# A change to a kernel

A Trainium2 kernel in Tile for eight cores. Each change is traced through the code before it is run; then its result is given, and at the end why.

## The inputs

From the reference program:

~~~python
kernel_name = 'mk_xattn_ffn_d2_seqx_r4_cc5652'
~~~

The reference program's inputs, by name, type and shape, before any split over the cores:

~~~text
x: bfloat16 [8, 512, 256]
ctx_1024: bfloat16 [8, 64, 256]
mask_Bx1x1xS2_ff0: bfloat16 [8, 1, 1, 64]
L0_xattn_wq: bfloat16 [256, 256]
L0_xattn_bq: bfloat16 [256]
L0_xattn_wk: bfloat16 [256, 256]
L0_xattn_bk: bfloat16 [256]
L0_xattn_wv: bfloat16 [256, 256]
L0_xattn_bv: bfloat16 [256]
L0_xattn_wo: bfloat16 [256, 256]
L0_xattn_bo: bfloat16 [256]
L0_ffn_w_router: bfloat16 [256]
L0_ffn_w_block: bfloat16 [256, 256]
L1_xattn_Wq: bfloat16 [256, 256]
L1_xattn_bq: bfloat16 [256]
L1_xattn_Wk: bfloat16 [256, 256]
L1_xattn_bk: bfloat16 [256]
L1_xattn_Wv: bfloat16 [256, 256]
L1_xattn_bv: bfloat16 [256]
L1_xattn_Wo: bfloat16 [256, 256]
L1_xattn_bo: bfloat16 [256]
L1_ffn_gate_w: bfloat16 [8, 256]
L1_ffn_gate_up_proj: bfloat16 [8, 2048, 256]
L1_ffn_down_proj: bfloat16 [8, 256, 1024]
~~~

## The kernel

This version passes the check below. Parts that the changes do not touch are left out, as marked.

~~~python
import contextlib
import numpy as np
import ml_dtypes
import concourse.bass as bass
from concourse import mybir
from concourse.dve_ops import TENSOR_TENSOR_REDUCE
from concourse.libnrt import CoreAddress, logical_to_physical_core_id
from concourse.replica_groups import get_dma_mask_from_physical
A = mybir.AluOpType
F = mybir.ActivationFunctionType
AX = mybir.AxisListType
f32 = mybir.dt.float32
f16 = mybir.dt.float16
# ... lines 14 to 36 left out
def kernel(tc, ins, outs):
# ... lines 38 to 42 left out
    with tc.tile_pool(name="wp", bufs=1) as wp, tc.tile_pool(name="sp", bufs=1) as sp, \
            tc.tile_pool(name="tp", bufs=2) as tp, contextlib.ExitStack() as front:
# ... lines 45 to 52 left out
        class InOrder:
            def __init__(self, eng):
                self.eng = eng
            def __getattr__(self, name):
                f = getattr(self.eng, name)
                return lambda *a, **k: seq(f(*a, **k))
        V, S, T, G = InOrder(nc.vector), InOrder(nc.scalar), InOrder(nc.tensor), InOrder(nc.gpsimd)
        def psS(dt=f32, n=1024):
            return ps.tile([128, n], dt, name="psS", tag="S", bufs=2)
        def psA(dt=f32, n=512):
            return ps.tile([128, n], dt, name="psA", tag="a", bufs=3)
        def psW(dt=f32, n=512):
            return ps.tile([128, n], dt, name="psW", tag="w", bufs=1)
        S.preload_act_table_set("natural_log_exp_and_others")
        xb = sp.tile([128, 4, 256], bf16, name="xb", tag="xh", bufs=3)
# ... lines 68 to 76 left out
        slots = {"L0_xattn_wk": (0, 0), "L0_xattn_wq": (0, 1), "L0_xattn_wv": (0, 2), "L0_xattn_wo": (0, 3), "L0_ffn_w_block": (1, 4),
                 "L1_xattn_Wk": (1, 0), "L1_xattn_Wq": (1, 1), "L1_xattn_Wv": (1, 2), "L1_xattn_Wo": (1, 3)}
        def load_w(name, eng):
            a, b = slots[name]
            t = wraw[a][:, b]
            eng.dma_start(out=t, in_=ins[name].rearrange("(a p) d -> p a d", p=128))
            return t
        def load_col(name, eng):
            t = wp.tile([128, 2], bf16, name="c_" + name)
            eng.dma_start(out=t[:], in_=ins[name].rearrange("(a p) -> p a", p=128))
            return t
        def load_row(name, eng):
            t = wp.tile([128, 256], bf16, name="r_" + name)
            eng.dma_start(out=t[:], in_=ins[name][:].unsqueeze(0).to_broadcast([128, 256]))
            return t
        wk0 = load_w("L0_xattn_wk", nc.scalar)
        wq0 = load_w("L0_xattn_wq", nc.scalar)
# ... lines 94 to 101 left out
        gur = sp.tile([128, 16, 256], bf16, name="gur", tag="pT", bufs=2)
        nc.sync.dma_start(out=gur[:], in_=ins["L1_ffn_gate_up_proj"].rearrange("e (a p) d -> p (e a) d", p=128))
        xr = sp.tile([128, 4, 256], f32, name="xr0", tag="xf", bufs=5)
        x1 = sp.tile([128, 4, 256], f32, name="x1", tag="xf", bufs=5)
        dnr = sp.tile([128, 2, 1024], bf16, name="dnr", tag="xf", bufs=5)
        nc.sync.dma_start(out=dnr[:], in_=ins["L1_ffn_down_proj"].rearrange("e (a p) d -> p (e a) d", p=128))
        wr = load_row("L0_ffn_w_router", nc.sync)
        wk1 = load_w("L1_xattn_Wk", nc.sync)
        bk1 = load_col("L1_xattn_bk", nc.sync)
        mk = sp.tile([128, 64], bf16, name="mk")
        nc.sync.dma_start(out=mk[:], in_=ins["mask_Bx1x1xS2_ff0"].rearrange("b o q k -> (b o q) k").to_broadcast([128, 64]))
        wv1 = load_w("L1_xattn_Wv", nc.sync)
        wo1 = load_w("L1_xattn_Wo", nc.sync)
        bv1 = load_col("L1_xattn_bv", nc.sync)
        bo1 = load_row("L1_xattn_bo", nc.sync)
        gw = sp.tile([8, 256], bf16, name="gw")
        nc.sync.dma_start(out=gw[:], in_=ins["L1_ffn_gate_w"][:, :])
        wb = load_w("L0_ffn_w_block", nc.sync)
        wq1 = load_w("L1_xattn_Wq", nc.sync)
        bq1 = load_col("L1_xattn_bq", nc.sync)
        iota = sp.tile([128, 1024], f16, name="iota")
        nc.sync.dma_start(out=iota[:], in_=iot[:, :].to_broadcast([128, 1024]))
        identb = ck[:, 0:128]
# ... lines 125 to 127 left out
        ones = ck2[:, 1024:1152]
        tri = ck2[:, 1152:1280]
        eps = sp.tile([128, 1], f32, name="eps")
        V.memset(eps[:], 1e-5)
        msb = []
        for L in range(2):
            msb.append([])
            for h in range(2):
                t = sp.tile([128, 2, 128], bf16, name="ms%d%d" % (L, h))
                G.memset(t[:], 0.0)
                if L:
                    G.memset(t[:, :, 64:67], 1.0)
                msb[-1].append(t)
        ident16 = sp.tile([128, 128], f16, name="ident16")
        ident32 = sp.tile([128, 128], f32, name="ident32")
        m2f = sp.tile([128, 2], f32, name="m2f")
        G.tensor_copy(ident16[:], identb)
        G.tensor_copy(m2f[:], m2[:, 0:32:16])
        def cols_f32(b, name):
            t = sp.tile([128, 2], f32, name=name)
            G.tensor_copy(t[:], b[:])
            return t
        def evac(eng, dst, src):
            if eng is S:
                S.copy(dst, src)
            else:
                eng.tensor_copy(dst, src)
        def transpose_w(w, o, eng, pt):
            for k in range(2):
                for a in range(2):
                    T.transpose(pt[:, k * 256 + a * 128:k * 256 + (a + 1) * 128], w[:, a, k * 128:(k + 1) * 128], identb)
            evac(eng, o.rearrange("p a d -> p (a d)"), pt[:])
        def k_mm(wkT, pk):
            for hh in range(2):
                for k in range(2):
                    T.matmul(pk[:, hh * 64:hh * 64 + 64], lhsT=wkT[:, k, hh * 128:(hh + 1) * 128], rhs=cT[:, k, 0, :], start=(k == 0), stop=(k == 1))
        def spread(kbd, hh, kt, eng):
            eng.tensor_tensor(kbd[:, hh], kt[:].unsqueeze(1).to_broadcast([128, 8, 64]), kmask.unsqueeze(2).to_broadcast([128, 8, 64]), op=A.mult)
        def prep_v(L, wvT, pv):
            for k in range(2):
                T.matmul(pv[:, 0:256], lhsT=cT[:, k].rearrange("p r c -> p (r c)"), rhs=wvT[:, k, :], start=(k == 0), stop=(k == 1))
            vbd = wp.tile([128, 8, 34], f16, name="vbd%d" % L)
            G.tensor_copy(vbd[:, :, 32:34], m2[:, 0:32:16].unsqueeze(1).to_broadcast([128, 8, 2]))
            for i in range(2):
                S.activation(vbd[:, :, i * 16:(i + 1) * 16], pv[:, 0:256].rearrange("p (j c) -> p j c", j=8)[:, :, i * 16:(i + 1) * 16], F.Copy, scale=m2f[:, i:i + 1])
            return vbd
        def prep_b(L, woT, bv, bo, pb):
            for k in range(2):
                T.matmul(pb[:, 0:256], lhsT=bv[:, k:k + 1].to_broadcast([128, 128]), rhs=woT[:, k, :], start=(k == 0), stop=False)
            T.matmul(pb[:, 0:256], lhsT=identb, rhs=bo[:], start=False, stop=True)
            bc = wp.tile([128, 256], f32, name="bc%d" % L)
# ... lines 179 to 188 stand in the diff
        def nbias(mv, rs, nb, a, b):
            V.scalar_tensor_tensor(nb[:, a:b], mv[:, a:b, 0], -1.0, rs[:, a:b], A.mult, A.mult)
        def ln_tiles(name):
            return (sp.tile([128, 4, 2], f32, name="mv" + name), sp.tile([128, 4], f32, name="rs" + name),
                    sp.tile([128, 4], f32, name="nb" + name))
        def apply(o, x, rs, nb, j, eng):
            if eng is S:
                S.activation(o[:, j, :], x[:, j, :], F.Identity, bias=nb[:, j:j + 1], scale=rs[:, j:j + 1])
            else:
                eng.tensor_scalar(o[:, j, :], x[:, j, :], rs[:, j:j + 1], nb[:, j:j + 1], A.mult, A.add)
        def to_T(xn, o, h, eng):
            pt = psA(f16, 512)
            for k in range(2):
                for i in range(2):
# ... lines 203 to 214 stand in the diff
                T.matmul(sc[:, hh * 512:(hh + 1) * 512], lhsT=qT[:, hh, j * 128:(j + 1) * 128], rhs=kbd[:, hh].rearrange("p h k -> p (h k)"), start=True, stop=(mrow is None))
                if mrow is not None:
                    T.matmul(sc[:, hh * 512:(hh + 1) * 512], lhsT=ones, rhs=mrow, start=False, stop=True)
# ... lines 218 to 228 stand in the diff
                o = sT[:, i * 256:(i + 1) * 256]
                T.matmul(o, lhsT=kbd[:, hh, 2 * i:2 * i + 2, :].rearrange("p h k -> p (h k)"), rhs=qT[:, hh, h * 256:(h + 1) * 256], start=True, stop=False)
                T.matmul(o, lhsT=indL[:, hh * 4 + i, :], rhs=mT[:, h * 256:(h + 1) * 256], start=False, stop=True)
            S.activation(pT[:, hh * 4:hh * 4 + 4, :].rearrange("p a c -> p (a c)"), sT[:], F.Exp)
        def pv_mm(pT, vbd, i):
            pc = psA()
            for jp in range(8):
                T.matmul(pc[:, jp * 34:(jp + 1) * 34], lhsT=pT[:, jp, i * 128:(i + 1) * 128], rhs=vbd[:, jp, :], start=True, stop=True)
            return pc[:, 0:272].rearrange("p (j c) -> p j c", j=8)
        def normalise(pcs, cn, h):
            rds = []
            for i in range(2):
                rds.append(tp.tile([128, 8, 2], f32, name="rdn"))
                V.reciprocal(rds[i][:], pcs[i][:, :, 32:34])
            for i in range(2):
                V.tensor_tensor(cn[:, 2 * h + i, :].rearrange("p (j s c) -> p j s c", j=8, s=2), pcs[i][:, :, 0:32].rearrange("p j (s c) -> p j s c", s=2), rds[i][:].unsqueeze(3).to_broadcast([128, 8, 2, 16]), op=A.mult)
        def o_mm(cT_, woT, h):
            po = psA()
            for i in range(2):
                for hh in range(2):
                    T.matmul(po[:, i * 256:(i + 1) * 256], lhsT=cT_[:, hh, (2 * h + i) * 128:(2 * h + i + 1) * 128], rhs=woT[:, hh, :], start=(hh == 0), stop=(hh == 1))
            return po
        def residual(xo, xres, po, h):
            V.tensor_tensor(xo[:, 2 * h:2 * h + 2, :].rearrange("p a d -> p (a d)"), po[:], xres[:, 2 * h:2 * h + 2, :].rearrange("p a d -> p (a d)"), op=A.add)
        xn0 = sp.tile([128, 4, 256], f16, name="xn0", tag="xh", bufs=3)
        xT0 = sp.tile([128, 2, 512], f16, name="xT0", tag="xT", bufs=2)
        mv, rs, nb = ln_tiles("a0")
        stats(xb, 0, mv)
        rstd(mv, rs, 0, 2)
        stats(xb, 1, mv)
        rstd(mv, rs, 2, 4)
        pt = psA(bf16, 512)
        for k in range(2):
            T.transpose(pt[:, k * 128:k * 128 + 64], cx[:, k * 128:(k + 1) * 128], identb[0:64, 0:64])
        cT = sp.tile([128, 2, 2, 64], bf16, name="cT")
        nbias(mv, rs, nb, 0, 2)
        V.tensor_copy(cT[:], pt[:].rearrange("p (k c) -> p k c", k=4)[:, 0:2, 0:64].unsqueeze(2).to_broadcast([128, 2, 2, 64]))
        apply(xn0, xb, rs, nb, 0, V)
# ... lines 267 to 276 stand in the diff
        for hh in (1, 0):
# ... lines 278 to 284 stand in the diff
        qT0 = sp.tile([128, 2, 512], f16, name="qT0", tag="qT", bufs=1)
        q_half(wq0T, xT0, qT0, bqf0, 0)
        q_half(wq0T, xT0, qT0, bqf0, 1)
        sc = [scores(qT0, kbd0, None, 0), scores(qT0, kbd0, None, 1)]
        rowmax(msb[0][0][:, 0, 0:16], sc[0])
        rowmax(msb[0][0][:, 1, 0:16], sc[1])
        G.tensor_copy(ident32[:], identb)
        transpose_w(wv0, wv0T, S, psW(bf16, 512))
        transpose_w(wo0, wo0T, S, psW(bf16, 512))
# ... lines 294 to 300 stand in the diff
        bc0 = prep_b(0, wo0T, bv0, bo0, psA())
        for j in range(4):
            G.tensor_tensor(xr[:, j, :], xb[:, j, :], bc0[:], op=A.add)
        mine = sp.tile([128, 4096], bf16, name="mine", tag="pT", bufs=2)
# ... lines 305 to 438 stand in the diff
        mr = sp.tile([128, 64], f32, name="mr")
        G.tensor_copy(mh[:, 0, :], mf[:])
        G.tensor_tensor(mr[:], mf[:], mh[:, 0, :], op=A.subtract)
        G.tensor_copy(mh[:, 1, :], mr[:])
        G.tensor_tensor(mh[:, 2, :], mr[:], mh[:, 1, :], op=A.subtract)
        def mask_rows(r0, name):
            m = sp.tile([128, 64], bf16, name=name)
            t = sp.tile([128, 3, 64], bf16, name=name + "t")
            for r in range(3):
                G.tensor_tensor(t[:, r, :], mh[:, r, :], identb[:, r0 + r:r0 + r + 1].to_broadcast([128, 64]), op=A.mult)
            G.tensor_tensor(m[:], t[:, 0, :], t[:, 1, :], op=A.add)
            G.tensor_tensor(m[:], m[:], t[:, 2, :], op=A.add)
            return m
        mrow = mask_rows(0, "mrow0")
        mr512 = sp.tile([128, 8, 64], bf16, name="mr512")
        G.tensor_copy(mr512[:], mrow[:].unsqueeze(1).to_broadcast([128, 8, 64]))
        mrow2 = mask_rows(64, "mrow2")
# ... lines 456 to 467 stand in the diff
        wo1T = wraw[1][:, 5]
        def gate_prep():
            pg = psW()
            for k in range(2):
                T.transpose(pg[:, k * 8:k * 8 + 8], gwc[:, k * 128:(k + 1) * 128], ident32[0:8, 0:8])
            S.copy(gtmp[:, :, 0:8], pg[:, 0:16].rearrange("p (k c) -> p k c", k=2))
            G.tensor_copy(gwT[:, :, 0:8], gtmp[:, :, 0:8])
            G.tensor_tensor(gwT[:, :, 8:16], gtmp[:, :, 0:8], gwT[:, :, 0:8], op=A.subtract)
            transpose_w(wo1, wo1T, S, psW(bf16, 512))
            pg = psW()
            for f in range(2):
                for k in range(2):
                    T.matmul(pg[:, f * 16:(f + 1) * 16], lhsT=wo1T[:, k, f * 128:(f + 1) * 128], rhs=gwT[:, k, :], start=(k == 0), stop=(k == 1))
            gt2 = sp.tile([128, 2, 16], f32, name="gt2")
            S.copy(gt2[:], pg[:, 0:32].rearrange("p (k c) -> p k c", k=2))
# ... lines 483 to 488 stand in the diff
            inc += cc.remote_dma_broadcast_einops(everd[:], mind[:], remote_sem=recv, repeat="R p f -> S p R f")
            cc.wait_inc(recv, inc, acquire=[every[:], everd[:]])
        xr1 = sp.tile([128, 4, 256], f32, name="xr1", tag="xf", bufs=5)
        x3 = sp.tile([128, 4, 256], f32, name="x3", tag="xf", bufs=5)
        xn2 = sp.tile([128, 4, 256], f16, name="xn2", tag="xh", bufs=3)
        xT2 = sp.tile([128, 2, 512], f16, name="xT2", tag="xT", bufs=2)
        hl = sp.tile([128, 2, 4, 256], f16, name="hl", tag="pT", bufs=2)
        mrow = mr512[:].rearrange("p h k -> p (h k)")
        def split_residual(j):
            G.tensor_tensor(xr1[:, j, :], x2[:, j, :], bc1[:], op=A.add)
            G.tensor_copy(hl[:, 0, j, :], xr1[:, j, :])
            G.tensor_tensor(hl[:, 1, j, :], xr1[:, j, :], hl[:, 0, j, :], op=A.subtract)
        merge(1)
        rstd(mv2, rs2, 0, 2)
        nbias(mv2, rs2, nb2, 0, 2)
        apply(xn2, x2, rs2, nb2, 1, S)
        apply(xn2, x2, rs2, nb2, 0, V)
        stats(x2, 1, mv2)
        rstd(mv2, rs2, 2, 4)
        to_T(xn2, xT2, 0, S)
        nbias(mv2, rs2, nb2, 2, 4)
        apply(xn2, x2, rs2, nb2, 3, S)
        apply(xn2, x2, rs2, nb2, 2, V)
        qT1 = sp.tile([128, 2, 512], f16, name="qT1", tag="qT", bufs=1)
        q_half(wq1, xT2, qT1, bqf1, 0)
        sc = [scores(qT1, kbd1, mrow, 0)]
        to_T(xn2, xT2, 1, V)
        q_half(wq1, xT2, qT1, bqf1, 1)
        sc.append(scores(qT1, kbd1, mrow, 1))
        mx = [sp.tile([128, 2, 16], f32, name="mx%d" % h) for h in range(2)]
        r1 = [sp.tile([128, 2, 16], f32, name="r1%d" % h) for h in range(2)]
        def split_max(h):
            ms = msb[1][h]
            G.tensor_copy(ms[:, :, 0:16], mx[h][:])
            G.tensor_tensor(r1[h][:], mx[h][:], ms[:, :, 0:16], op=A.subtract)
            G.tensor_copy(ms[:, :, 16:32], r1[h][:])
            G.tensor_tensor(ms[:, :, 32:48], r1[h][:], ms[:, :, 16:32], op=A.subtract)
        split_residual(0)
# ... lines 527 to 547 stand in the diff
            for k in range(2):
                for i in range(2):
                    T.transpose(pt[:, k * 256 + i * 128:k * 256 + (i + 1) * 128], hl[:, part, 2 * h + i, k * 128:(k + 1) * 128], ident16[:])
            evac(eng, xhl[h][:, part].rearrange("p k c -> p (k c)"), pt[:])
        exps(kbd1, qT1, ind1, mT1, pT1[1], 1, 0)
        residual_T(0, 0, V)
        exps(kbd1, qT1, ind1, mT1, pT1[1], 1, 1)
        residual_T(0, 1, V)
        cn1 = sp.tile([128, 4, 256], f16, name="cn1", tag="xh", bufs=3)
        cTx1 = sp.tile([128, 2, 512], f16, name="cTx1", tag="cTx", bufs=1)
        lg = sp.tile([128, 4, 8], f32, name="lg")
        top = sp.tile([128, 4, 8], f32, name="top")
        def gate(h):
            pl = psW()
            for i in range(2):
                j = 2 * h + i
                mm = [(xhl[h][:, part, k, i * 128:(i + 1) * 128], gwT[:, k, :]) for part in range(2) for k in range(2)]
                mm += [(cTx1[:, hh, j * 128:(j + 1) * 128], wgT[:, hh, :]) for hh in range(2)]
                for n, (l, r) in enumerate(mm):
                    T.matmul(pl[:, i * 16:(i + 1) * 16], lhsT=l, rhs=r, start=(n == 0), stop=(n == len(mm) - 1))
            V.tensor_reduce(lg[:, 2 * h:2 * h + 2, :], pl[:, 0:32].rearrange("p (a s e) -> p a e s", a=2, s=2), axis=AX.X, op=A.add)
            for j in (2 * h, 2 * h + 1):
                V.max(top[:, j, :], lg[:, j, :])
        pcs = [pv_mm(pT1[0], vbd1, 0), pv_mm(pT1[0], vbd1, 1)]
        normalise(pcs, cn1, 0)
        residual_T(1, 0, V)
        to_T(cn1, cTx1, 0, V)
        pcs = [pv_mm(pT1[1], vbd1, 0), pv_mm(pT1[1], vbd1, 1)]
        po0 = o_mm(cTx1, wo1, 0)
        normalise(pcs, cn1, 1)
        residual_T(1, 1, S)
        to_T(cn1, cTx1, 1, S)
        residual(x3, xr1, po0, 0)
        gate(0)
        mv3, rs3, nb3 = ln_tiles("g")
        gate(1)
        sl = sp.tile([128, 4, 8], f32, name="sl")
        slb = sp.tile([128, 4, 8], bf16, name="slb")
        e1 = sp.tile([128, 4, 8], f32, name="e1")
        V.tensor_tensor(slb[:], lg[:], top[:, :, 1:2].to_broadcast([128, 4, 8]), op=A.is_ge)
        po1 = o_mm(cTx1, wo1, 1)
        pr = psA()
        for j in range(4):
            T.matmul(pr[:, 32:40], lhsT=ones, rhs=slb[:, j, :], start=(j == 0), stop=(j == 3))
        T.matmul(pr[:, 0:32], lhsT=tri, rhs=slb[:].rearrange("p j e -> p (j e)"), start=True, stop=False)
        for j in range(3):
            T.matmul(pr[:, 8 * (j + 1):32], lhsT=ones, rhs=slb[:, j:j + 1, :].to_broadcast([128, 3 - j, 8]), start=False, stop=(j == 2))
        V.tensor_tensor(sl[:], lg[:], top[:, :, 1:2].to_broadcast([128, 4, 8]), op=A.is_ge)
        stats(x3, 0, mv3)
        rstd(mv3, rs3, 0, 2)
        ni = sp.tile([1, 8], mybir.dt.int32, name="ni")
        V.tensor_scalar(ni[:], pr[0:1, 32:40], 1.0, None, A.max)
        rl = sp.tile([128, 4, 8], f32, name="rl")
        V.scalar_tensor_tensor(rl[:], pr[:, 0:32].rearrange("p (j e) -> p j e", j=4), 1.0, sl[:], A.add, A.mult)
        cn8 = sp.tile([128, 8], f32, name="cn8")
        residual(x3, xr1, po1, 1)
        nbias(mv3, rs3, nb3, 0, 2)
        stats(x3, 1, mv3)
        V.tensor_copy(cn8[:], pr[:, 32:40])
        xn3h = sp.tile([128, 4, 256], bf16, name="xn3h", tag="xh", bufs=3)
        apply(xn3h, x3, rs3, nb3, 0, S)
        apply(xn3h, x3, rs3, nb3, 1, S)
        rstd(mv3, rs3, 2, 4)
        S.preload_act_table_set("silu_and_others")
        dd = sp.tile([128, 4], f32, name="dd")
        V.tensor_tensor(dd[:], top[:, :, 1], top[:, :, 0], op=A.subtract)
        nbias(mv3, rs3, nb3, 2, 4)
        apply(xn3h, x3, rs3, nb3, 2, V)
        apply(xn3h, x3, rs3, nb3, 3, V)
        V.tensor_tensor(dd[:], dd[:], rs3[:], op=A.mult)
# ... lines 618 to 626 left out
        V, S, T, G = nc.vector, nc.scalar, nc.tensor, nc.gpsimd
# ... lines 628 to 631 left out
        xg = [sp.tile([128, 2, 512], bf16, name="xg%d" % i, tag=t, bufs=1) for i, t in enumerate(("qT", "cTx"))]
        sgt = [sp.tile([128, 2, 512], bf16, name="sg%d" % i, tag="xT", bufs=2) for i in range(2)]
# ... lines 634 to 642 left out
        def gather(e, eng):
            for k in range(2):
                px = psY()
                for j in range(4):
                    seq(T.matmul(px[:].shape_from_register(sT[e]), lhsT=xn3h[:, j, k * 128:(k + 1) * 128], rhs=P[e % 2][:, j, :].shape_from_register(sT[e]), start=(j == 0), stop=(j == 3)))
                o = xg[e % 2][:, k, :]
                if eng is S:
                    seq(S.activation(o.shape_from_register(s1[e]), px[:].shape_from_register(s1[e]), F.Copy))
                else:
                    seq(V.tensor_copy(o.shape_from_register(sV[e]), px[:].shape_from_register(sV[e])))
        def gate_up(e, it):
            sg = sgt[it // 2 % 2][:, it % 2, :]
            pg = ps2.tile([128, 2, 512], f32, name="psG", tag="gu", bufs=3)
            for half in range(2):
                for k in range(2):
                    c0 = k * 2048 + half * 1024 + it * 128
                    seq(T.matmul(pg[:, half, :].shape_from_register(sT[e]), lhsT=every[:, e, c0:c0 + 128], rhs=xg[e % 2][:, k, :].shape_from_register(sT[e]), start=(k == 0), stop=(k == 1)))
            seq(S.activation(sg.shape_from_register(s1[e]), pg[:, 0, :].shape_from_register(s1[e]), F.Silu))
            seq(V.custom_op(TENSOR_TENSOR_REDUCE, out=actt[e % 2][:, it, :].shape_from_register(sV[e]), in0=pg[:, 1, :].shape_from_register(sV[e]), in1=sg.shape_from_register(sV[e]), s1=1.0))
        def down(e):
            for k in range(2):
                py = psY()
                for it in range(8):
                    seq(T.matmul(py[:].shape_from_register(sT[e]), lhsT=everd[:, e, it * 256 + k * 128:it * 256 + (k + 1) * 128], rhs=actt[e % 2][:, it, :].shape_from_register(sT[e]), start=(it == 0), stop=(it == 7)))
                seq(S.activation(yl[e % 2][:, k, :].shape_from_register(s1[e]), py[:].shape_from_register(s1[e]), F.Copy))
# ... lines 668 to 671 left out
        def offsets():
# ... lines 673 to 675 left out
            for i, d in enumerate((1, 2, 4)):
                a_, b_ = o2[:, i % 2, :], o2[:, (i + 1) % 2, :]
                seq(V.tensor_copy(b_[:, 0:d], a_[:, 0:d]))
                seq(V.tensor_tensor(b_[:, d:8], a_[:, d:8], a_[:, 0:8 - d], op=A.add))
# ... lines 680 to 685 left out
        def choices():
            seq(V.tensor_tensor(gk[:], rl[:], off.unsqueeze(1).to_broadcast([128, 4, 8]), op=A.add))
            seq(V.tensor_tensor(e1[:], lg[:], top[:, :, 0:1].to_broadcast([128, 4, 8]), op=A.is_ge))
            seq(V.tensor_tensor(g1[:], gk[:], e1[:], op=A.mult))
            seq(V.tensor_reduce(gs[:, 0, :], g1[:], axis=AX.X, op=A.add))
            seq(V.tensor_tensor(sl[:], sl[:], e1[:], op=A.subtract))
            seq(V.tensor_tensor(g1[:], gk[:], sl[:], op=A.mult))
            seq(V.tensor_reduce(gs[:, 1, :], g1[:], axis=AX.X, op=A.add))
            seq(S.activation(w2[:], dd[:], F.Tanh, scale=0.5))
            seq(V.tensor_scalar(w1[:], w2[:], -0.5, 0.5, A.mult, A.add))
            seq(V.tensor_scalar(w2[:], w2[:], 0.5, 0.5, A.mult, A.add))
        Pw = [sp.tile([128, 4, 512], f16, name="Pw%d" % i, tag="xf", bufs=5) for i in range(2)]
        PT = [sp.tile([128, 4, 512], f16, name="PT%d" % i, tag="xf", bufs=5) for i in range(2)]
        q1 = sp.tile([128, 512], f16, name="q1", tag="jk2")
        q2 = sp.tile([128, 512], f16, name="q2", tag="jk3")
        def combine_weights(i, j, eng):
            q = q1 if eng is V else q2
            w = Pw[i][:, j, :]
            io = iota[:, i * 512:(i + 1) * 512]
            return (lambda: seq(eng.tensor_scalar(q[:], io, gs[:, 0, j:j + 1], w1[:, j:j + 1], A.is_equal, A.mult)),
                    lambda: seq(eng.tensor_scalar(w, io, gs[:, 1, j:j + 1], w2[:, j:j + 1], A.is_equal, A.mult)),
                    lambda: seq(eng.tensor_tensor(w, q[:], w, op=A.add)))
        def combine_T(i, c):
            pt = psY(f16, 512)
# ... lines 710 to 747 left out
        for c in range(0, 8, 2):
            pt = psY(bf16, 512)
# ... lines 750 to 782 left out
~~~

## The check

Each version is built for the chip and then run in the instruction-level simulator with its race detector on. The run must end, and the outputs must be finite and agree with the reference within bounds. A version can fail by a data race, a semaphore race, a deadlock, NaN or inf, wrong values, a read of memory that it has not written, or a refusal by the build. The simulator fills memory that was never written with NaN and refuses most reads of bytes that still belong to an earlier tile. Tile gives a tile its slot at its first write; tiles of one tag take their slots in the order in which the code first writes them, while other ready work may be reordered; a deadlock over slots is found when the kernel is built. The race detector takes semaphore waits and drains, with what follows from them, as order. Queue order serves between TensorE's matmuls and transposes, except in the row-tile case below; on another engine it does not order a compute instruction's write after an earlier compute instruction's read, whatever the distance. It also counts as data races, when nothing orders them, two engines on one PSUM bank and 32-partition quadrant, reads included; two matmuls from different row tiles of one tiling mode into one bank and quadrant; and two Pool instructions in which different Q7 cores both read or both write the same 16 partitions, the cores being counted from each operand's start partition. A wait on an engine's compute instruction covers its earlier compute instructions. Most reads of SBUF or PSUM bytes last written under another tensor's name are refused, padding included.

## Change 1, to the kernel above

~~~diff
--- before.py
+++ after.py
@@ -179,10 +179,12 @@
             S.copy(bc[:], pb[:, 0:256])
             return bc
         def stats(x, h, mv):
+            sts = []
             for j in (2 * h, 2 * h + 1):
-                st = tp.tile([128, 6], f32, name="st", bufs=4)
-                V.bn_stats(st[:], x[:, j, :])
-                V.bn_aggr(mv[:, j, :], st[:])
+                sts.append(tp.tile([128, 6], f32, name="st", bufs=4))
+                V.bn_stats(sts[-1][:], x[:, j, :])
+            for i in range(2):
+                V.bn_aggr(mv[:, 2 * h + i, :], sts[i][:])
         def rstd(mv, rs, a, b):
             S.activation(rs[:, a:b], mv[:, a:b, 1], F.Ln, bias=eps[:])
             S.activation(rs[:, a:b], rs[:, a:b], F.Exp, scale=-0.5)
@@ -203,12 +205,12 @@
                     T.transpose(pt[:, k * 256 + i * 128:k * 256 + (i + 1) * 128], xn[:, 2 * h + i, k * 128:(k + 1) * 128], ident16[:])
             evac(eng, o[:, :, h * 256:(h + 1) * 256], pt[:].rearrange("p (k c) -> p k c", k=2))
         def q_half(wqT, xT, qT, bqf, h):
-            pq = psA()
+            pq = (psA(), psW() if h else psA())
             for hh in range(2):
                 for k in range(2):
-                    T.matmul(pq[:, hh * 256:(hh + 1) * 256], lhsT=wqT[:, k, hh * 128:(hh + 1) * 128], rhs=xT[:, k, h * 256:(h + 1) * 256], start=(k == 0), stop=(k == 1))
-            S.activation(qT[:, 0, h * 256:(h + 1) * 256], pq[:, 0:256], F.Identity, bias=bqf[:, 0:1])
-            V.tensor_scalar(qT[:, 1, h * 256:(h + 1) * 256], pq[:, 256:512], bqf[:, 1:2], None, A.add)
+                    T.matmul(pq[hh][:, 0:256], lhsT=wqT[:, k, hh * 128:(hh + 1) * 128], rhs=xT[:, k, h * 256:(h + 1) * 256], start=(k == 0), stop=(k == 1))
+            S.activation(qT[:, 0, h * 256:(h + 1) * 256], pq[0][:, 0:256], F.Identity, bias=bqf[:, 0:1])
+            V.tensor_scalar(qT[:, 1, h * 256:(h + 1) * 256], pq[1][:, 0:256], bqf[:, 1:2], None, A.add)
         def scores(qT, kbd, mrow, j):
             sc = psS()
             for hh in range(2):
@@ -218,11 +220,11 @@
             return sc
         def rowmax(o, sc):
             V.tensor_reduce(o, sc[:].rearrange("p (h k) -> p h k", h=16), axis=AX.X, op=A.max)
-        def max_T(ms, mT, h):
+        def max_T(ms, mT, h, eng):
             pm = psA(bf16, 512)
             for i in range(2):
                 T.transpose(pm[:, i * 128:(i + 1) * 128], ms[:, i, :], identb)
-            S.copy(mT[:, h * 256:(h + 1) * 256], pm[:, 0:256])
+            evac(eng, mT[:, h * 256:(h + 1) * 256], pm[:, 0:256])
         def exps(kbd, qT, indL, mT, pT, h, hh):
             sT = psS()
             for i in range(4):
@@ -267,10 +269,11 @@
         apply(xn0, xb, rs, nb, 1, V)
         wk0T, wq0T, wv0T, wo0T = (wtr[:, i] for i in range(4))
         transpose_w(wk0, wk0T, S, psA(bf16, 512))
+        transpose_w(wq0, wq0T, S, psW(bf16, 512))
         nbias(mv, rs, nb, 2, 4)
-        to_T(xn0, xT0, 0, S)
         pk = psA()
         k_mm(wk0T, pk)
+        to_T(xn0, xT0, 0, S)
         apply(xn0, xb, rs, nb, 2, V)
         kbd0 = wp.tile([128, 2, 8, 64], f16, name="kbd0")
         kts = [sp.tile([128, 64], f32, name="kt%d" % i) for i in range(4)]
@@ -278,7 +281,6 @@
             V.tensor_scalar(kts[hh][:], pk[:, hh * 64:hh * 64 + 64], bk0[:, hh:hh + 1], None, A.add)
         spread(kbd0, 1, kts[1], G)
         bqf0 = cols_f32(bq0, "bqf0")
-        transpose_w(wq0, wq0T, S, psW(bf16, 512))
         apply(xn0, xb, rs, nb, 3, V)
         spread(kbd0, 0, kts[0], V)
         to_T(xn0, xT0, 1, V)
@@ -294,7 +296,7 @@
         sc.append(scores(qT0, kbd0, None, 2))
         rowmax(msb[0][1][:, 0, 0:16], sc[2])
         mT0 = sp.tile([128, 512], bf16, name="mT0", tag="mT")
-        max_T(msb[0][0], mT0, 0)
+        max_T(msb[0][0], mT0, 0, S)
         sc.append(scores(qT0, kbd0, None, 3))
         rowmax(msb[0][1][:, 1, 0:16], sc[3])
         vbd0 = prep_v(0, wv0T, psA())
@@ -305,134 +307,46 @@
         mind = sp.tile([128, 2048], bf16, name="mind", tag="xf", bufs=5)
         every = sp.tile([128, 8, 4096], bf16, name="every", tag="every", bufs=1)
         everd = sp.tile([128, 8, 2048], bf16, name="everd")
-        def expert_T(n, eng):
-            pt = psW(bf16, 512)
-            if n < 8:
-                a, q = n // 4, n % 4
-                for i in range(4):
-                    T.transpose(pt[:, i * 128:(i + 1) * 128], gur[:, q * 4 + i, a * 128:(a + 1) * 128], identb)
-                evac(eng, mine[:, n * 512:(n + 1) * 512], pt[:])
+        def expert_T(n):
+            pt = psS(bf16, 2048)
+            if n < 4:
+                for q in (2 * n, 2 * n + 1):
+                    for i in range(4):
+                        T.transpose(pt[:, (q % 2) * 512 + i * 128:(q % 2) * 512 + (i + 1) * 128], gur[:, q % 4 * 4 + i, q // 4 * 128:(q // 4 + 1) * 128], identb)
+                S.copy(mine[:, n * 1024:(n + 1) * 1024], pt[:, 0:1024])
             else:
-                q = n - 8
-                for i in range(2):
-                    for a in range(2):
-                        T.transpose(pt[:, i * 256 + a * 128:i * 256 + (a + 1) * 128], dnr[:, a, (q * 2 + i) * 128:(q * 2 + i + 1) * 128], identb)
-                evac(eng, mind[:, q * 512:(q + 1) * 512], pt[:])
+                n -= 4
+                for q in (2 * n, 2 * n + 1):
+                    for i in range(2):
+                        for a in range(2):
+                            c0 = (q % 2) * 512 + i * 256 + a * 128
+                            T.transpose(pt[:, c0:c0 + 128], dnr[:, a, (q * 2 + i) * 128:(q * 2 + i + 1) * 128], identb)
+                S.copy(mind[:, n * 1024:(n + 1) * 1024], pt[:, 0:1024])
         pT0 = [sp.tile([128, 8, 256], f16, name="pT0%d" % h, tag="pTh", bufs=2) for h in range(2)]
         exps(kbd0, qT0, ind, mT0, pT0[0], 0, 0)
-        expert_T(0, V)
+        max_T(msb[0][1], mT0, 1, V)
         exps(kbd0, qT0, ind, mT0, pT0[0], 0, 1)
-        max_T(msb[0][1], mT0, 1)
-        expert_T(1, V)
+        kbd1 = wp.tile([128, 2, 8, 64], f16, name="kbd1")
+        pk = psW()
+        k_mm(wk1, pk)
+        for hh in range(2):
+            V.tensor_scalar(kts[2 + hh][:], pk[:, hh * 64:hh * 64 + 64], bk1[:, hh:hh + 1], None, A.add)
+        gst = sp.tile([8, 6], f32, name="gst")
+        gmv = sp.tile([8, 2], f32, name="gmv")
+        V.bn_stats(gst[:], gw[:])
+        V.bn_aggr(gmv[:], gst[:])
         exps(kbd0, qT0, ind, mT0, pT0[1], 1, 0)
-        expert_T(2, V)
         wst = sp.tile([128, 6], f32, name="wst")
         wmv = sp.tile([128, 2], f32, name="wmv")
         V.bn_stats(wst[:], wr[:])
         V.bn_aggr(wmv[:], wst[:])
         wrc = sp.tile([128, 256], f32, name="wrc")
+        spread(kbd1, 0, kts[2], G)
+        spread(kbd1, 1, kts[3], G)
         G.tensor_scalar(wrc[:], wr[:], wmv[:, 0:1], None, A.subtract)
         exps(kbd0, qT0, ind, mT0, pT0[1], 1, 1)
-        expert_T(3, V)
-        cn0 = sp.tile([128, 4, 256], f16, name="cn0", tag="xh", bufs=3)
-        cTx0 = sp.tile([128, 2, 512], f16, name="cTx0", tag="cTx", bufs=1)
-        pcs = [pv_mm(pT0[0], vbd0, 0), pv_mm(pT0[0], vbd0, 1)]
-        expert_T(4, V)
-        normalise(pcs, cn0, 0)
-        to_T(cn0, cTx0, 0, V)
-        expert_T(5, V)
-        pcs = [pv_mm(pT0[1], vbd0, 0), pv_mm(pT0[1], vbd0, 1)]
-        po0 = o_mm(cTx0, wo0T, 0)
-        normalise(pcs, cn0, 1)
-        to_T(cn0, cTx0, 1, S)
-        residual(x1, xr, po0, 0)
-        mv1, rs1, nb1 = ln_tiles("f")
-        stats(x1, 0, mv1)
-        rstd(mv1, rs1, 0, 2)
-        po1 = o_mm(cTx0, wo0T, 1)
-        raw = sp.tile([128, 4], f32, name="raw")
-        def router(j):
-            jk = tp.tile([128, 256], f32, name="jk", bufs=1)
-            V.scalar_tensor_tensor(jk[:], x1[:, j, :], 1.0, wrc[:], A.mult, A.mult, accum_out=raw[:, j:j + 1])
-        router(0)
-        router(1)
-        residual(x1, xr, po1, 1)
-        expert_T(6, S)
-        xn1h = sp.tile([128, 4, 256], f16, name="xn1h", tag="xh", bufs=3)
-        xT1 = sp.tile([128, 2, 512], f16, name="xT1", tag="xT", bufs=2)
-        v1 = sp.tile([128, 4, 256], f32, name="v1", tag="xf", bufs=5)
-        scr = sp.tile([128, 4], f32, name="scr")
-        nscr = sp.tile([128, 4], f32, name="nscr")
-        nbias(mv1, rs1, nb1, 0, 2)
-        V.tensor_tensor(scr[:, 0:2], raw[:, 0:2], rs1[:, 0:2], op=A.mult)
-        apply(xn1h, x1, rs1, nb1, 1, S)
-        apply(xn1h, x1, rs1, nb1, 0, V)
-        pbs = psA()
-        def spread_scores(h):
-            for j in (2 * h, 2 * h + 1):
-                T.transpose(pbs[:, j * 128:(j + 1) * 128], scr[:, j:j + 1].to_broadcast([128, 128]), ident32[:])
-        spread_scores(0)
-        stats(x1, 1, mv1)
-        expert_T(7, S)
-        rstd(mv1, rs1, 2, 4)
-        router(2)
-        router(3)
-        S.preload_act_table_set("gelu_apprx_tanh_and_others")
-        nbias(mv1, rs1, nb1, 2, 4)
-        V.tensor_tensor(scr[:, 2:4], raw[:, 2:4], rs1[:, 2:4], op=A.mult)
-        V.tensor_scalar(nscr[:], scr[:], -1.0, None, A.mult)
-        spread_scores(1)
-        apply(xn1h, x1, rs1, nb1, 2, V)
-        apply(xn1h, x1, rs1, nb1, 3, G)
-        for j in range(4):
-            G.tensor_tensor(v1[:, j, :], x1[:, j, :], xn1h[:, j, :], op=A.add)
-        to_T(xn1h, xT1, 0, S)
-        def block(h):
-            ph = psA()
-            for i in range(2):
-                j = h * 2 + i
-                for k in range(2):
-                    T.matmul(ph[:, i * 256:(i + 1) * 256], lhsT=xT1[:, k, j * 128:(j + 1) * 128], rhs=wb[:, k, :], start=(k == 0), stop=(k == 1))
-            return ph
-        phs = [block(0)]
-        rankv = sp.tile([128, 2], f32, name="rankv")
-        ranks = sp.tile([128, 2], f32, name="ranks")
-        sel = [sp.tile([128, 2], f32, name="sel%d" % h) for h in range(2)]
-        for i in range(2):
-            jk2 = sp.tile([128, 512], bf16, name="jk2%d" % i, tag="jk2")
-            V.tensor_scalar(jk2[:], pbs[:], scr[:, i:i + 1], 0.0, A.is_gt, A.add, accum_out=rankv[:, i:i + 1])
-        for i in range(2):
-            jk2 = sp.tile([128, 512], bf16, name="jk3%d" % i, tag="jk3")
-            S.activation(jk2[:], pbs[:], F.Sign, bias=nscr[:, 2 + i:3 + i], accum_out=ranks[:, i:i + 1])
-        V.tensor_scalar(sel[0][:], rankv[:], 383.5, None, A.is_lt)
-        to_T(xn1h, xT1, 1, V)
-        V.tensor_scalar(sel[1][:], ranks[:], 256.0, None, A.is_lt)
-        ges = [sp.tile([128, 2, 256], f32, name="ge%d" % h, tag="ge%d" % h) for h in range(2)]
-        S.activation(ges[0][:].rearrange("p a d -> p (a d)"), phs[0][:], F.Gelu_apprx_tanh)
-        phs.append(block(1))
-        S.activation(ges[1][:].rearrange("p a d -> p (a d)"), phs[1][:], F.Gelu_apprx_tanh)
-        S.preload_act_table_set("natural_log_exp_and_others")
-        x2 = sp.tile([128, 4, 256], f32, name="x2", tag="xf", bufs=5)
-        mv2, rs2, nb2 = ln_tiles("a1")
-        V.tensor_tensor(ges[0][:], ges[0][:], xn1h[:, 0:2, :], op=A.subtract)
-        G.tensor_tensor(ges[1][:], ges[1][:], xn1h[:, 2:4, :], op=A.subtract)
-        def merge(h):
-            for i in range(2):
-                V.scalar_tensor_tensor(x2[:, 2 * h + i, :], ges[h][:, i, :], sel[h][:, i:i + 1], v1[:, 2 * h + i, :], A.mult, A.add)
-        merge(0)
-        stats(x2, 0, mv2)
-        for n in range(8, 12):
-            expert_T(n, S)
-        kbd1 = wp.tile([128, 2, 8, 64], f16, name="kbd1")
-        bkf1 = cols_f32(bk1, "bkf1")
-        bqf1 = cols_f32(bq1, "bqf1")
-        pk = psW()
-        k_mm(wk1, pk)
-        for hh in range(2):
-            S.activation(kts[2 + hh][:], pk[:, hh * 64:hh * 64 + 64], F.Identity, bias=bkf1[:, hh:hh + 1])
-            spread(kbd1, hh, kts[2 + hh], G)
-        vbd1 = prep_v(1, wv1, psW())
-        bc1 = prep_b(1, wo1, bv1, bo1, psW())
+        gwc = sp.tile([8, 256], f32, name="gwc", tag="mT")
+        G.tensor_scalar(gwc[:], gw[:], gmv[:, 0:1], None, A.subtract)
         mf = sp.tile([128, 64], f32, name="mf")
         G.tensor_scalar(mf[:], mk[:], -1e9, None, A.mult)
         mh = sp.tile([128, 3, 64], bf16, name="mh")
@@ -456,12 +370,99 @@
         ind1 = sp.tile([128, 8, 128], bf16, name="ind1")
         for r in range(2):
             G.tensor_tensor(ind1[:, :, r * 64:(r + 1) * 64], ind[:, :, r * 64:(r + 1) * 64], mrow2[:].unsqueeze(1).to_broadcast([128, 8, 64]), op=A.add)
-        gst = sp.tile([8, 6], f32, name="gst")
-        gmv = sp.tile([8, 2], f32, name="gmv")
-        gwc = tp.tile([8, 256], f32, name="gwc", tag="jk", bufs=1)
-        V.bn_stats(gst[:], gw[:])
-        V.bn_aggr(gmv[:], gst[:])
-        G.tensor_scalar(gwc[:], gw[:], gmv[:, 0:1], None, A.subtract)
+        bqf1 = cols_f32(bq1, "bqf1")
+        cn0 = sp.tile([128, 4, 256], f16, name="cn0", tag="xh", bufs=3)
+        cTx0 = sp.tile([128, 2, 512], f16, name="cTx0", tag="cTx", bufs=1)
+        pcs = [pv_mm(pT0[0], vbd0, 0), pv_mm(pT0[0], vbd0, 1)]
+        normalise(pcs, cn0, 0)
+        expert_T(0)
+        to_T(cn0, cTx0, 0, V)
+        pcs = [pv_mm(pT0[1], vbd0, 0), pv_mm(pT0[1], vbd0, 1)]
+        po0 = o_mm(cTx0, wo0T, 0)
+        normalise(pcs, cn0, 1)
+        expert_T(1)
+        to_T(cn0, cTx0, 1, S)
+        residual(x1, xr, po0, 0)
+        mv1, rs1, nb1 = ln_tiles("f")
+        stats(x1, 0, mv1)
+        rstd(mv1, rs1, 0, 2)
+        po1 = o_mm(cTx0, wo0T, 1)
+        expert_T(2)
+        expert_T(3)
+        raw = sp.tile([128, 4], f32, name="raw")
+        def router(j):
+            jk = tp.tile([128, 256], f32, name="jk", bufs=1)
+            V.scalar_tensor_tensor(jk[:], x1[:, j, :], 1.0, wrc[:], A.mult, A.mult, accum_out=raw[:, j:j + 1])
+        router(0)
+        router(1)
+        residual(x1, xr, po1, 1)
+        xn1h = sp.tile([128, 4, 256], f16, name="xn1h", tag="xh", bufs=3)
+        xT1 = sp.tile([128, 2, 512], f16, name="xT1", tag="xT", bufs=2)
+        v1 = sp.tile([128, 4, 256], f32, name="v1", tag="xf", bufs=5)
+        scr = sp.tile([128, 4], f32, name="scr")
+        nscr = sp.tile([128, 4], f32, name="nscr")
+        nbias(mv1, rs1, nb1, 0, 2)
+        V.tensor_tensor(scr[:, 0:2], raw[:, 0:2], rs1[:, 0:2], op=A.mult)
+        apply(xn1h, x1, rs1, nb1, 1, G)
+        apply(xn1h, x1, rs1, nb1, 0, V)
+        pbs = [psA(), psA()]
+        def spread_scores(h):
+            for p in pbs:
+                for j in (2 * h, 2 * h + 1):
+                    T.transpose(p[:, j * 128:(j + 1) * 128], scr[:, j:j + 1].to_broadcast([128, 128]), ident32[:])
+        spread_scores(0)
+        stats(x1, 1, mv1)
+        rstd(mv1, rs1, 2, 4)
+        router(2)
+        router(3)
+        S.preload_act_table_set("gelu_apprx_tanh_and_others")
+        nbias(mv1, rs1, nb1, 2, 4)
+        V.tensor_tensor(scr[:, 2:4], raw[:, 2:4], rs1[:, 2:4], op=A.mult)
+        V.tensor_scalar(nscr[:], scr[:], -1.0, None, A.mult)
+        spread_scores(1)
+        apply(xn1h, x1, rs1, nb1, 2, V)
+        apply(xn1h, x1, rs1, nb1, 3, G)
+        for j in range(4):
+            G.tensor_tensor(v1[:, j, :], x1[:, j, :], xn1h[:, j, :], op=A.add)
+        to_T(xn1h, xT1, 0, S)
+        expert_T(4)
+        def block(h):
+            ph = psW() if h else psA()
+            for i in range(2):
+                j = h * 2 + i
+                for k in range(2):
+                    T.matmul(ph[:, i * 256:(i + 1) * 256], lhsT=xT1[:, k, j * 128:(j + 1) * 128], rhs=wb[:, k, :], start=(k == 0), stop=(k == 1))
+            return ph
+        phs = [block(0)]
+        expert_T(5)
+        rankv = sp.tile([128, 2], f32, name="rankv")
+        ranks = sp.tile([128, 2], f32, name="ranks")
+        sel = [sp.tile([128, 2], f32, name="sel%d" % h) for h in range(2)]
+        for i in range(2):
+            jk2 = sp.tile([128, 512], bf16, name="jk2%d" % i, tag="jk2")
+            V.tensor_scalar(jk2[:], pbs[0][:], scr[:, i:i + 1], 0.0, A.is_gt, A.add, accum_out=rankv[:, i:i + 1])
+        for i in range(2):
+            jk2 = sp.tile([128, 512], bf16, name="jk3%d" % i, tag="jk3")
+            S.activation(jk2[:], pbs[1][:], F.Sign, bias=nscr[:, 2 + i:3 + i], accum_out=ranks[:, i:i + 1])
+        V.tensor_scalar(sel[0][:], rankv[:], 383.5, None, A.is_lt)
+        to_T(xn1h, xT1, 1, V)
+        V.tensor_scalar(sel[1][:], ranks[:], 256.0, None, A.is_lt)
+        ges = [sp.tile([128, 2, 256], f32, name="ge%d" % h, tag="ge%d" % h) for h in range(2)]
+        S.activation(ges[0][:].rearrange("p a d -> p (a d)"), phs[0][:], F.Gelu_apprx_tanh)
+        phs.append(block(1))
+        S.activation(ges[1][:].rearrange("p a d -> p (a d)"), phs[1][:], F.Gelu_apprx_tanh)
+        S.preload_act_table_set("natural_log_exp_and_others")
+        x2 = sp.tile([128, 4, 256], f32, name="x2", tag="xf", bufs=5)
+        mv2, rs2, nb2 = ln_tiles("a1")
+        V.tensor_tensor(ges[0][:], ges[0][:], xn1h[:, 0:2, :], op=A.subtract)
+        G.tensor_tensor(ges[1][:], ges[1][:], xn1h[:, 2:4, :], op=A.subtract)
+        def merge(h):
+            for i in range(2):
+                V.scalar_tensor_tensor(x2[:, 2 * h + i, :], ges[h][:, i, :], sel[h][:, i:i + 1], v1[:, 2 * h + i, :], A.mult, A.add)
+        merge(0)
+        stats(x2, 0, mv2)
+        vbd1 = prep_v(1, wv1, psA())
+        bc1 = prep_b(1, wo1, bv1, bo1, psA())
         gwT = sp.tile([128, 2, 16], f16, name="gwT")
         wgT = sp.tile([128, 2, 16], f16, name="wgT")
         gtmp = sp.tile([128, 2, 16], f32, name="gtmp")
@@ -483,6 +484,7 @@
             G.tensor_tensor(gt2[:, :, 0:8], gt2[:, :, 0:8], gt2[:, :, 8:16], op=A.add)
             G.tensor_copy(wgT[:, :, 0:8], gt2[:, :, 0:8])
             G.tensor_tensor(wgT[:, :, 8:16], gt2[:, :, 0:8], wgT[:, :, 0:8], op=A.subtract)
+        gate_prep()
         with tc.collective(replica_groups=GROUPS, shared_outs=[every[:], everd[:]], sems=1) as cc:
             (recv,) = cc.sems
             inc = cc.remote_dma_broadcast_einops(every[:], mine[:], remote_sem=recv, repeat="R p f -> S p R f")
@@ -527,21 +529,20 @@
         split_residual(1)
         rowmax(mx[0][:, 0, :], sc[0])
         rowmax(mx[0][:, 1, :], sc[1])
-        gate_prep()
         split_max(0)
         split_residual(2)
         sc.append(scores(qT1, kbd1, mrow, 2))
         rowmax(mx[1][:, 0, :], sc[2])
         mT1 = sp.tile([128, 512], bf16, name="mT1", tag="mT")
         sc.append(scores(qT1, kbd1, mrow, 3))
-        max_T(msb[1][0], mT1, 0)
+        max_T(msb[1][0], mT1, 0, S)
         rowmax(mx[1][:, 1, :], sc[3])
         split_max(1)
         split_residual(3)
         pT1 = [sp.tile([128, 8, 256], f16, name="pT1%d" % h, tag="pTh", bufs=2) for h in range(2)]
         exps(kbd1, qT1, ind1, mT1, pT1[0], 0, 0)
+        max_T(msb[1][1], mT1, 1, V)
         exps(kbd1, qT1, ind1, mT1, pT1[0], 0, 1)
-        max_T(msb[1][1], mT1, 1)
         xhl = [sp.tile([128, 2, 2, 256], f16, name="xhl%d" % h, tag="ge%d" % h) for h in range(2)]
         def residual_T(h, part, eng):
             pt = psW(f16, 512)
~~~

### Trace

1. Hunks in order.
- `stats`: both `bn_stats` come before both `bn_aggr` (tag "st", 4 slots).
- `q_half`: two PSUM tiles, psA+psA for h=0 and psA+psW for h=1.
- `max_T`: gains an engine argument.
- Front: the `wq0` transpose moves up, and `k_mm` goes ahead of `to_T`.
- `expert_T`: six calls on psS in place of twelve on psW.
- `kbd1`, gate-row statistics, `gwc`, mask rows and `ind1` move up; `gwc` goes from tag "jk" to tag "mT".
- `kts[2+hh]` is made on V with `bk1`, and `bkf1` goes.
- `apply(xn1h, ..., 1, G)` replaces S; `pbs` becomes two tiles; `block(1)` uses psW; `prep_v`/`prep_b` of layer 1 use psA.
- `gate_prep()` moves ahead of the collective.

2. PSUM total. Tag "S" holds 1024 fp32 = 4096 B = 2 banks, times 2 slots = 4. Tag "a" has 3 and tag "w" has 1, which makes 8. `psS(bf16, 2048)` is 4096 B, the same slot size. `expert_T` writes and reads only columns 0:1024 = 2048 B, so one bank, all written before `S.copy`.

3. `expert_T` indices. n=0: q=0,1, source `gur[:, q%4*4+i, 0:128]`, destination `mine[:, 0:1024]`, with q=1 at PSUM 512. The old code put tile q at q*512 with `a = q//4` and `q%4`; n*1024+(q%2)*512 equals q*512. n=3: q=6,7, a=1, `q%4`=2,3, destination 3072:4096. n=4 becomes 0: q=0,1, `dnr` columns 0..511, `mind[:, 0:1024]`. n=5 becomes 1: q=2,3, `mind[:, 1024:2048]`. Both tiles are fully written before the broadcast. All six calls exist: 0, 1, 2, 3, 4, 5.

4. `stats`. h=0 takes two "st" slots and h=1 the other two. Is each aggregate paired with its own statistic? `sts[i]` goes with `2*h+i`, and j runs 2h, 2h+1, so the pairs match. The write-to-read dependency on V goes through tracked tiles and gets a semaphore.

5. `q_half`. `pq[0][:, 0:256]` and `pq[1][:, 0:256]` are each a complete start/stop group, and exactly those columns are read. The two banks are now separate for S and V. For h=1 the psW holder before it in layer 0 is the `wq0` transpose, released by an S copy already queued. The next user, `transpose_w(wv0, ...)`, waits for V's `tensor_scalar`, which stands earlier in V's order. No cycle.

6. Front order on tag "a": cx transpose, wk transpose, `pk`, then `to_T` needs a fourth. The cx tile is freed by V's `cT` copy, which stands before both `apply` calls in V. `k_mm` needs `wk0T` (S) and `cT` (V), both earlier. S runs wk evac, wq evac, then the `to_T` evac. `wq0` is a DMA load issued at the top. No circle forms.

7. `max_T(msb[0][1], mT0, 1, V)` falls between two `exps` of h=0. Those read `mT[:, 0:256]` while this writes 256:512. `evac` sends V to `tensor_copy`, a bf16 PSUM read and an SBUF write, legal. Its input `msb[0][1]` was filled by the rowmax of sc[2] and sc[3], both already traced. The layer-1 call follows `split_max(1)`.

8. Tag "mT", one slot: `mT0`, `gwc`, `mT1`. Each is 1024 B per partition (512 bf16, 256 fp32). Does `gwc` displace `mT0` too early? Its first write comes after `exps(kbd0, ..., 1, 1)`, the last reader of `mT0`; Pool waits for TensorE there, and those matmuls need only S, V and earlier Pool work. Would `mT1` wait for a later reader of `gwc`? The readers are the transposes in `gate_prep()`, now called before the collective, while `mT1` is first written after the layer-1 scores. Had the call stayed in its old place it would still precede `max_T`. The order mT0, gwc, mT1 closes without overlap.

9. `kbd1`: `k_mm(wk1, pk)` uses psW and `cT`, both ready. `V.tensor_scalar(..., bk1[:, hh:hh+1], ...)` takes a bf16 pointer scalar from SBUF; the Trainium skill's Vector page says the engine reads a [P,1] scalar at its own dtype and converts it. `bkf1` has no printed reader left. `kts` comes before `spread`.

10. Tag "a" around `pbs`, three slots. `po1` is freed by `residual(x1, xr, po1, 1)` on V, which precedes the `scr` multiply that the transposes need. `pbs[0]`, `pbs[1]` take two and `to_T(xn1h, xT1, 0, S)` the third. `block(0)` takes a slot after that S evac. `to_T(xn1h, xT1, 1, V)` then needs one of four holders: `pbs[0]` is released by the two V `is_gt` reads, queued before its own V evac, and they need only `spread_scores(1)`, earlier on TensorE. This also opens. `block(1)` on psW finds `pk` long released and is freed by the second Gelu. `prep_v` and `prep_b` follow.

11. `pbs` contents: each `p` receives j=0,1 and then j=2,3, so all 512 columns are filled in both. V reads one bank and S the other; reader-against-reader on one bank is gone.

12. Tag "S": `expert_T(0)` follows four `exps`, each released by an S Exp. Every expert tile is freed by an S copy with no dependency on later TensorE work, so the layer-1 scores get slots.

13. Tag "xf", five slots. The three early tiles are `xr`, `dnr`, `x1`; then `v1` (Pool adds stand before `expert_T(4)`) and `mind`. That is five. `x2` is sixth and needs `xr`, whose last reader is `residual(..., po1, 1)`, earlier. `xr1` and `x3` take the slots of `dnr` (last read in `expert_T(5)`) and `x1` (last read by Pool's `v1` adds). `Pw`/`PT` need four, with `x3` possibly kept: `v1`, `mind`, `x2`, `xr1` are released by then. The fit holds.

14. Tag "pT": `gur`, `mine`, then `hl`, which needs `gur`; last read in `expert_T(3)`. Tag "xh": `xn1h` is fourth and can take that of `xb`, last read by Pool's `xr` adds. Its first writer is now Pool, `tensor_scalar` with fp32 pointers on SBUF, legal there; no PSUM operand.

15. `gate_prep()` early: `gwT`, `wgT`, `gtmp`, `ident32`, `wo1` and `wo1T` are all set before the call. `wo1T` sits in `wraw[1][:, 5]`. The lines that allocate `wraw` are left out; the old call wrote that slice after the collective, so moving it earlier only shortens the distance. Mask helpers read `mk`, `identb` and `ind`, and `ind` was already used by layer-0 `exps`.

16. Activation tables: no Ln or Exp falls between the gelu preload and its return; only copies, Sign and Gelu do. SBUF does not grow: `gwc` shares a slot of its size.

17. Weighing. No fault was found. The riskiest new access is `gwc` in the single "mT" slot, closed by the `gate_prep()` call standing before `max_T(msb[1][0], mT1, 0, S)` and the last `exps` of layer 0 standing before its write; next is the fourth and fifth use of tag "a" around `pbs`, closed by V's rank reads. The forecast is a pass.

Verdict before the run: it passes the check (chance of passing: 87 in 100).

### Result

The version passed the check.

## Why change 1 passed

A near version deadlocked:

~~~text
concourse.bass_interp.DeadlockException: Deadlock detected!
Tile jk_541 (needed by I-542, InstTensorScalarPtr from kernel.py::58) is waiting for a slot of tag 'jk' (without tag= or offset=, a tile's tag is its name) of pool 'tp' (bufs=1); all of that tag's slots are held by gwc_355.
If the tiles on a line above must be live at the same time, raise bufs= for their tag or give some of them another tag.
Core 0, ins I-544, InstTensorScalarPtr from kernel.py::58 deadlocked waiting for instruction I-542, InstTensorScalarPtr from kernel.py::58 to start in instruction I-544
[cut]
~~~

From that version to this one:

~~~diff
--- before.py
+++ after.py
@@ -334,5 +334,4 @@
         gst = sp.tile([8, 6], f32, name="gst")
         gmv = sp.tile([8, 2], f32, name="gmv")
-        gwc = tp.tile([8, 256], f32, name="gwc", tag="jk", bufs=1)
         V.bn_stats(gst[:], gw[:])
         V.bn_aggr(gmv[:], gst[:])
@@ -347,4 +346,5 @@
         G.tensor_scalar(wrc[:], wr[:], wmv[:, 0:1], None, A.subtract)
         exps(kbd0, qT0, ind, mT0, pT0[1], 1, 1)
+        gwc = sp.tile([8, 256], f32, name="gwc", tag="mT")
         G.tensor_scalar(gwc[:], gw[:], gmv[:, 0:1], None, A.subtract)
         mf = sp.tile([128, 64], f32, name="mf")
@@ -485,4 +485,5 @@
             G.tensor_copy(wgT[:, :, 0:8], gt2[:, :, 0:8])
             G.tensor_tensor(wgT[:, :, 8:16], gt2[:, :, 0:8], wgT[:, :, 0:8], op=A.subtract)
+        gate_prep()
         with tc.collective(replica_groups=GROUPS, shared_outs=[every[:], everd[:]], sems=1) as cc:
             (recv,) = cc.sems
@@ -529,5 +530,4 @@
         rowmax(mx[0][:, 0, :], sc[0])
         rowmax(mx[0][:, 1, :], sc[1])
-        gate_prep()
         split_max(0)
         split_residual(2)
~~~

The easiest place to break was `gwc`. Its Pool write now comes before `router(0)`, while its readers, the transposes in `gate_prep()`, come after. Its slot therefore stays held across the whole router stretch.

In the near version that slot was the only one of tag "jk". The message says `jk_541` waits while all slots are "held by gwc_355". I-542 is likely the `scalar_tensor_tensor` of a `router` call. In TensorE's `InOrder` sequence the transposes of `gate_prep()` stood after the layer-1 `scores` calls, which need `x2`, hence `sel`, `scr` and `raw`, which `router` fills. The slot could only be freed by work behind the waiter, which is a cycle.

The line that prevents this is `gwc = sp.tile([8, 256], f32, name="gwc", tag="mT")`. Neighbours on that tag fit. `mT0` is last read by `exps(kbd0, qT0, ind, mT0, pT0[1], 1, 1)`, just before `gwc` is written, and `mT1` is first written by `max_T(msb[1][0], mT1, 0, S)`, after `gate_prep()`. The call's old place also preceded that `max_T`, so the retag alone would break the printed cycle (not run).

The kernel before change 1 used tag "jk" too. There `gwc` was written after `router(3)`, so no `jk` tile came behind it. The slot rule comes from the message.

On a chip. No chip run of this version is shown, and a pass in the simulator leaves that open.

The trace in hindsight. The forecast was right. Step 8 decided it by following `mT0`, `gwc`, `mT1` through the single slot. It did not spell out the danger of keeping tag "jk", though step 1 recorded the move.

Step 10 is false in "needs one of four holders". Tag "a" has three slots, and the holders then are `pbs[0]`, `pbs[1]` and `block(0)`'s tile, because the first `to_T` tile is already released. Its conclusion stands.

Step 15 rested on left-out lines for `wraw`, and its "only shortens the distance" was a guess. The pass settles that doubt and the slot doubts of steps 6, 10, 13 and 14 for the build and simulator.

To carry over. When a tile's write moves ahead of other users of its one-slot tag, check that its last reader does not depend on the next tile of that tag, and recheck the order on whichever tag it moves to.
